# A change to a kernel

A Trainium2 kernel in raw Bass. Each change is traced through the code before it is run; then its result is given, and at the end why.

## The inputs

From the reference program:

~~~python
kernel_name = 'mk_seq_preln_d1_jaxref_r8_4b14d4'
_drawn_inputs = setup_inputs
def setup_inputs(seed: int=0):
    np.random.seed(seed)
    _w = jnp.asarray
    def _L0_attn_setup():
        import jax, jax.numpy as jnp
        import numpy as np
        HEADS = 16
        def _fm(t):
            return jax.nn.elu(t) + 1.0
        key = jax.random.key(seed)
        ks = jax.random.split(key, 9)
        B, N, D = (4, 1024, 128)
        s = 1.0 / np.sqrt(D)
        return {'x': jax.random.normal(ks[0], (B, N, D), dtype=jnp.float32), 'wq': jax.random.normal(ks[1], (D, D), dtype=jnp.float32) * s, 'bq': jnp.zeros((D,), dtype=jnp.float32), 'wk': jax.random.normal(ks[2], (D, D), dtype=jnp.float32) * s, 'bk': jnp.zeros((D,), dtype=jnp.float32), 'wv': jax.random.normal(ks[3], (D, D), dtype=jnp.float32) * s, 'bv': jnp.zeros((D,), dtype=jnp.float32), 'wo': jax.random.normal(ks[4], (D, D), dtype=jnp.float32) * s, 'bo': jnp.zeros((D,), dtype=jnp.float32)}
    _L0_attn_in = _L0_attn_setup()
    def _L0_ffn_setup():
        import jax, jax.numpy as jnp
        import numpy as np
        B, S, D, E, F = (2, 256, 128, 8, 512)
        key = jax.random.key(seed)
        ks = jax.random.split(key, 4)
        return {'hidden_states': jax.random.normal(ks[0], (B, S, D), dtype=jnp.float32), 'Wr': jax.random.normal(ks[1], (D, E), dtype=jnp.float32) * (1.0 / np.sqrt(D)), 'W1': jax.random.normal(ks[2], (E, D, F), dtype=jnp.float32) * (1.0 / np.sqrt(D)), 'b1': jnp.zeros((E, F), dtype=jnp.float32), 'W2': jax.random.normal(ks[3], (E, F, D), dtype=jnp.float32) * (1.0 / np.sqrt(F)), 'b2': jnp.zeros((E, D), dtype=jnp.float32)}
    _L0_ffn_in = _L0_ffn_setup()
    _d = {'L0_attn_x': _L0_attn_in['x'], 'L0_attn_wq': _L0_attn_in['wq'], 'L0_attn_bq': _L0_attn_in['bq'], 'L0_attn_wk': _L0_attn_in['wk'], 'L0_attn_bk': _L0_attn_in['bk'], 'L0_attn_wv': _L0_attn_in['wv'], 'L0_attn_bv': _L0_attn_in['bv'], 'L0_attn_wo': _L0_attn_in['wo'], 'L0_attn_bo': _L0_attn_in['bo'], 'L0_ffn_Wr': _L0_ffn_in['Wr'], 'L0_ffn_W1': _L0_ffn_in['W1'], 'L0_ffn_b1': _L0_ffn_in['b1'], 'L0_ffn_W2': _L0_ffn_in['W2'], 'L0_ffn_b2': _L0_ffn_in['b2']}
    _x0 = _d['L0_attn_x']
    _d['L0_attn_x'] = jax.random.normal(jax.random.fold_in(jax.random.key(seed), 1), (4, 512, 128), dtype=_x0.dtype)
    del _x0
    return _d
def setup_inputs(seed=0):
    import zlib
    import numpy as np
    out = dict(_drawn_inputs(seed))
    spreads = {'L0_attn_bq': (0.0, 2.0),
     'L0_attn_bk': (0.0, 2.0),
     'L0_attn_bv': (0.0, 0.1),
     'L0_attn_bo': (0.0, 0.1),
     'L0_ffn_b1': (0.0, 0.314),
     'L0_ffn_b2': (0.0, 0.1)}
    factors = {}
    for name, (base, spread) in spreads.items():
        noise = np.random.default_rng([zlib.crc32(name.encode()), seed]).standard_normal(out[name].shape)
        drawn = base * np.exp(spread * noise) if base else spread * noise
        out[name] = jnp.asarray(drawn.astype(out[name].dtype))
    for name, factor in factors.items():
        out[name] = (out[name] * factor).astype(out[name].dtype)
    return out
~~~

## The kernel

This version passes the check below. Parts that the changes do not touch are left out, as marked.

~~~python
from contextlib import ExitStack
import concourse.bass as bass
from concourse import mybir
F32 = mybir.dt.float32
F16 = mybir.dt.float16
BF16 = mybir.dt.bfloat16
I32 = mybir.dt.int32
U32 = mybir.dt.uint32
ALU = mybir.AluOpType
ACT = mybir.ActivationFunctionType
AX_X = mybir.AxisListType.X
P = 128
HEADS = 16
LN_EPS = 1e-5
DEN_EPS = 1e-6
WARM_START = (8, 3)
WARM_LAST = (2, 9, 2, 11, 4)
def preln_linear_attention_moe(nc, x, wcat, bias, W1, b1, W2, b2, out):
    B, N, D = x.shape
    E, _, F = W1.shape
    assert D == P and N % P == 0 and F % P == 0
    J = N // P
    T = B * J
    TOK = B * N
    HD = D // HEADS
    FC = F // P
    SLOT_TILES = T + E - 1
    AHEAD = (1, 2, J)
    BEHIND = (1, 2, J)
    def sure(blocks):
        return -(-(blocks * P - E * (P - 1)) // P)
    EARLY = sure((B - 1) * J)
    LATE = SLOT_TILES - EARLY
    MIDDLE = sure((B - 1) * J + BEHIND[-2]) - EARLY
    RING = 4
    W1_RING = EARLY
    HB_ACT = 3
    W1_ACT = 3
    GROUP = 4
    H_RING = 4
    SHIFTED, SCALE, PROB, NUMBER = D, D + 1, D + 2, D + 3
    ROW = D + 4
    REGION = 2 * TOK
    REGION_SHIFT = 12
    DE = D + E
    ND = D + HEADS
    VW = E + ND
    CNT = J * E
    SKIP = 2 * TOK
    WQ, WK, WR, WV, WO, WOR, BO = 0, D, 2 * D, 2 * D + E, 3 * D + E, 4 * D + E, 4 * D + 2 * E
    QUAD = 32
    BANK = 512
    NEAREST = 1.5 * 2 ** 23
    LV = max(len(AHEAD), len(BEHIND))
    SEG = LV * E - 1
    assert REGION == 1 << REGION_SHIFT and REGION >= TOK + P and E & (E - 1) == 0
    with ExitStack() as ctx:
        def sb(name, shape, dt=F32):
            return ctx.enter_context(nc.sbuf_tensor(name, shape, dt))
        def sem(name):
            return ctx.enter_context(nc.semaphore(name))
        rows_dram = nc.dram_tensor("routed_rows", [(E + 1) * REGION, ROW], F32, kind="Internal").ap()
# ... lines 63 to 81 left out
        before = sb("before", [P, P], F16)
# ... lines 83 to 89 left out
        tile_no = sb("tile_no", [P, LATE, SEG])
# ... lines 91 to 143 left out
        count_b = sb("count_b", [P, len(BEHIND) * E])
        width_b = sb("width_b", [P, len(BEHIND) * E])
        incl_b = sb("incl_b", [P, len(BEHIND) * E])
        past_b = sb("past_b", [P, LATE, len(BEHIND) * E - 1])
        step_b = sb("step_b", [P, 2, len(BEHIND) * E - 1])
        stepped_b = sb("stepped_b", [P, 2, LATE, len(BEHIND) * E - 1])
        stepped_c = sb("stepped_c", [P, MIDDLE, len(BEHIND) * E - 1])
        stepped_cn = sb("stepped_cn", [P, MIDDLE])
        start_c = sb("start_c", [P, MIDDLE], I32)
        stepped_n = sb("stepped_n", [P, 2, LATE])
        start_own = sb("start_own", [P, LATE], I32)
        last_first = sb("last_first", [P, 1])
        start_b = sb("start_b", [P, LATE], I32)
# ... lines 157 to 160 left out
        slot = sb("slot", [P, SLOT_TILES, ROW])
        hb = sb("hb", [P, H_RING, D])
# ... lines 163 to 165 left out
        psum = ctx.enter_context(nc.psum_tensor("psum", [P, 8 * BANK], F32))
        def bank(i, start=0, size=BANK):
            return psum[:, i * BANK + start:i * BANK + start + size]
# ... lines 169 to 189 left out
        ALONE = (0, SLOT_TILES - 1)
# ... lines 191 to 222 left out
        steps_s, early_ch, late_ch, early_expert, early_start, late_expert, late_start = (
            sem("steps_s"), sem("early_ch"), sem("late_ch"), sem("early_expert"), sem("early_start"), sem("late_expert"),
            sem("late_start"))
        slot_in = [sem(f"slot_in{i}") for i in range(SLOT_TILES)]
        y_out = sem("y_out")
        h_s, tT_mm, tT_s, w1_s, w1a_s = sem("h_s"), sem("tT_mm"), sem("tT_s"), sem("w1_s"), sem("w1a_s")
        ha_s, exp_ch, middle_start = sem("ha_s"), sem("exp_ch"), sem("middle_start")
        half_mm, hid_mm, hid_s, y_mm, xb_s, y_s = sem("half_mm"), sem("hid_mm"), sem("hid_s"), sem("y_mm"), sem("xb_s"), sem("y_s")
        block = ctx.enter_context(nc.Block())
        x_v = x.rearrange("b (p j) d -> b p j d", j=J)
        out_flat = out.rearrange("b n d -> (b n) d")
        xs = slice(0, D)
        def part_of(b, j):
            return min(g for g, end in enumerate(parts_of[b]) if end > j)
        def tiles(b):
            return slice(b * J, (b + 1) * J)
        def tile_values(engine, table, top, cols=slice(None)):
            return nc.values_load_multi_w_load_instructions(
                table[0:1, cols], engines=[engine], min_val=0, max_val=top,
                skip_runtime_bounds_check_because="sums of counts of tokens and tiles, which the shapes bound")[1]
        def late_values(engine, i):
            g = i - EARLY
            return tile_values(engine, expert_b, E - 1, slice(g, min(g + GROUP, LATE)))
        def late_group(i):
            return EARLY <= i < SLOT_TILES and (i - EARLY) % GROUP == 0
        @block.sync
        def _(sp):
            sp.dma_start(x_sb[:, 0:J // 2, :], x_v[0][:, 0:J // 2, :]).then_inc(x0_in[0], 16)
            sp.dma_start(bias_in[:], bias).then_inc(bias_in_s, 16)
            for b in range(1, B):
                sp.dma_start(x_sb[:, tiles(b), :], x_v[b]).then_inc(x_in[b], 16)
            sp.dma_start(b1_sb[:], b1).then_inc(b1_in, 16)
            for h in range(2):
                es = slice(h * E // 2, (h + 1) * E // 2)
                sp.dma_start(w1_sb[:, es, :], W1[es].rearrange("e d f -> d e f")).then_inc(w1_in, 16)
            for c in range(FC):
                sp.dma_start(w2_sb[c][:], W2[:, c * P:(c + 1) * P, :].rearrange("e p d -> p e d")).then_inc(w2_in, 16)
            sp.dma_start(b2_sb[:], b2.rearrange("e d -> (e d)").partition_broadcast(P)).then_inc(b2_in, 16)
            sp.wait_ge(number_s, 2)
            sp.dma_start(rows_dram.rearrange("(r n) c -> r n c", n=REGION)[0:E, REGION - P:, :].rearrange("r p c -> p r c"),
                         pad_rows[:].unsqueeze(1).broadcast_to([P, E, ROW])).then_inc(pads_out, 16)
            def rows_there(b, ends, i):
                low = EARLY if b == B - 1 else 0
                for g, end in enumerate(ends):
                    begin = ends[g - 1] if g else 0
                    first_tile = max(low, sure(b * J + begin)) if g else low
                    if i == first_tile:
                        sp.wait_ge(rows_out[b][g], 16 * (end - begin))
            sp.wait_ge(early_start, 1)
            at = tile_values(mybir.EngineType.SP, start_a, (E + 1) * REGION - P)
            for b in range(B - 2):
                sp.wait_ge(rows_out[b][0], 16 * J)
            for i in range(EARLY):
                rows_there(B - 2, AHEAD, i)
                sp.dma_start(slot[:, i, :], rows_dram[bass.ds(at[i], P), :]).then_inc(slot_in[i], 16)
            def load(i, at):
                rows_there(B - 1, BEHIND, i)
                sp.dma_start(slot[:, i, :], rows_dram[bass.ds(at, P), :]).then_inc(slot_in[i], 16)
            sp.wait_ge(middle_start, 1)
            at = tile_values(mybir.EngineType.SP, start_c, (E + 1) * REGION - P)
            for i in range(MIDDLE):
                load(EARLY + i, at[i])
            sp.wait_ge(late_start, 1)
            sp.wait_ge(pads_out, 16)
            ends = list(range(MIDDLE, LATE, GROUP)) + [LATE]
            for low, high in zip(ends, ends[1:]):
                at = tile_values(mybir.EngineType.SP, start_b, (E + 1) * REGION - P, slice(low, high))
                for i in range(low, high):
                    load(EARLY + i, at[i - low])
            sp.wait_ge(y_out, 16 * SLOT_TILES)
        @block.gpsimd
        def _(pool):
            n = [0]
            def cleared(ins):
                n[0] += 1
                ins.then_inc(pool_set, 1)
                pool.wait_ge(pool_set, n[0])
            def select(t, pattern, cm, op, fill, base=0):
                return pool.affine_select(out=t, in_=t, compare_op=op, fill=fill, base=base, pattern=pattern,
                                          channel_multiplier=cm)
# ... lines 303 to 324 left out
            def x_logits(b):
                pool.wait_ge(v_s, b + 1)
                pool.tensor_tensor(x_lg[:, tiles(b), :], v_sb[:, tiles(b), 0:E],
                                   sd1[:, tiles(b)].unsqueeze(2).broadcast_to([P, J, E]), ALU.mult).then_inc(xlg_s, 1)
            def ln2(b):
                pool.wait_ge(ve2_s, b + 1)
                pool.tensor_tensor(rows[:, tiles(b), SCALE], ve2[:, tiles(b)], minus_half[:], ALU.pow).then_inc(rs2_s, 1)
            def scatter_rows(b, js):
                pool.wait_ge(slot_at_s, b + 1)
                pool.wait_ge(prob_s, b + 1)
                pool.wait_ge(nm2_s, b + 1)
                for j in js:
                    t = b * J + j
                    pool.indirect_dma_start(
                        out=rows_dram, out_offset=bass.IndirectOffsetOnAxis(ap=slot_at[:, t:t + 1].bitcast(U32), axis=0),
                        in_=rows[:, t, :], in_offset=None, bounds_check=(E + 1) * REGION - 1, oob_is_err=False)\
                        .then_inc(rows_out[b][part_of(b, j)], 16)
            def scatter_output(i):
                pool.wait_ge(y_s, i + 1)
                pool.indirect_dma_start(
                    out=out_flat,
                    out_offset=bass.IndirectOffsetOnAxis(ap=slot[:, i, NUMBER:NUMBER + 1].bitcast(U32), axis=0),
                    in_=slot[:, i, xs], in_offset=None, bounds_check=TOK - 1, oob_is_err=False)\
                    .then_inc(y_out, 16)
            hm = head_mask[:, 0:D].rearrange("p (h e) -> p h e", e=HD)
            hs = head_mask[:, D:ND]
# ... lines 351 to 353 left out
            ln1(1)
            select(hm, [[HD, HEADS], [0, HD]], -1, ALU.is_ge, 0.0, base=HD - 1).then_inc(hmask_s, 1)
            select(hs, [[HD, HEADS]], -1, ALU.is_ge, 0.0, base=HD - 1).then_inc(hmask_s, 1)
            ln1(2)
            ln1(3)
# ... lines 359 to 362 left out
            pool.iota(region[:], pattern=[[0, J], [1, E]], base=1, channel_multiplier=0,
                      allow_small_or_imprecise_dtypes=True).then_inc(region_s, 1)
            x_logits(0)
            pool.wait_ge(dve_const, 3)
# ... lines 367 to 370 left out
            pool.iota(tile_row0[:], pattern=[[P, SLOT_TILES]], base=REGION, channel_multiplier=0,
                      allow_small_or_imprecise_dtypes=True).then_inc(tables_s, 1)
            pool.iota(part_no[:], pattern=[[0, 1]], base=0, channel_multiplier=1,
                      allow_small_or_imprecise_dtypes=True).then_inc(tables_s, 1)
            pool.iota(tile_no[:], pattern=[[1, LATE], [0, SEG]], base=0, channel_multiplier=0,
                      allow_small_or_imprecise_dtypes=True).then_inc(tables_s, 1)
            pool.memset(part16[:], 1.0 / P).then_inc(ones16_s, 1)
            pool.memset(round_a[:], 0.5 / P - 0.5).then_inc(ones16_s, 1)
            cleared(pool.memset(round_b[:], 0.5 - 0.5 / P))
            pool.memset(round_b[:, 0:(len(BEHIND) - 1) * E], 0.5 / P - 0.5).then_inc(ones16_s, 1)
            pool.memset(ones_e[:], 1.0).then_inc(tables_s, 1)
            pool.memset(take_incl[:], 0.0).then_inc(tables_s, 1)
# ... lines 383 to 402 left out
        def _(act):
# ... lines 404 to 410 left out
            def normalise(b, js):
                act.wait_ge(x_in[b] if b else x0_in[1], 16)
                act.wait_ge(nmr1_s, b + 1)
                for t in [b * J + j for j in js]:
                    act.activation(xn[:, t, :], x_sb[:, t, :], ACT.Identity, bias=nmr1[:, t:t + 1],
                                   scale=rs1[:, t:t + 1]).then_inc(xn_s, 1)
            def copy_xnT(b):
                act.wait_ge(xnT_mm, b + 1)
                j0 = 0 if b else J // 2
                act.copy(xnT[:, b * J + j0:(b + 1) * J, :],
                         xnT_ps[:, j0 * P:].rearrange("p (j d) -> p j d", d=P)).then_inc(xnT_s, 1)
            def exp_q(b):
                act.wait_ge(q_mm, b + 1)
                act.activation(e_q[:, b % 2, :], q_ps, ACT.Exp, bias=-1.0).then_inc(eq_s, 1)
            def exp_k(b):
                act.wait_ge(k_mm, b + 1)
                act.activation(e_k[:, b % 2 * J:(b % 2 + 1) * J, :], k_ps.rearrange("p (j d) -> p j d", j=J),
                               ACT.Exp, bias=-1.0).then_inc(ek_s, 1)
            def copy_v(b):
                act.wait_ge(v_mm, b + 1)
                act.copy(v_sb[:, tiles(b), 0:DE], v_ps).then_inc(v_s, 1)
            def copy_scT(b):
                act.wait_ge(scT_mm, b + 1)
                act.copy(scT[:, tiles(b), :], scT_ps.rearrange("p (j d) -> p j d", j=J)).then_inc(scT_s, 1)
            def add_eps(b):
                act.wait_ge(nd_mm, b + 1)
                if b == 0:
                    act.wait_ge(eps_s, 1)
                act.activation(den[:, tiles(b), :], nd_ps[:, :, D:ND], ACT.Identity, bias=den_eps[:]).then_inc(den_s, 1)
# ... lines 440 to 458 left out
            def last_x_logits():
                act.wait_ge(sd1_s, 1)
                act.wait_ge(v_s, B)
                for t in range((B - 1) * J, B * J):
                    act.activation(x_lg[:, t, :], v_sb[:, t, 0:E], ACT.Identity, scale=sd1[:, t:t + 1])\
                        .then_inc(xlg_last, 1)
            def stage_w1(i):
                act.copy(w1_st[:, i, :],
                         w1_sb[:].rearrange("p e f -> p (e f)")[:, bass.ds(expert[i] * F, F)]).then_inc(w1a_s, 1)
            for s in range(1, B - 1):
                normalise(s + 1, range(J))
# ... lines 470 to 491 left out
            for i in range(W1_ACT):
                stage_w1(i)
            def normal_rows(i):
                act.wait_ge(slot_in[i], 16)
                act.activation(hb[:, i % H_RING, :], slot[:, i, xs], ACT.Identity, bias=slot[:, i, SHIFTED:SHIFTED + 1],
                               scale=slot[:, i, SCALE:SCALE + 1]).then_inc(ha_s, 1)
            def copy_tT(i):
                act.wait_ge(tT_mm, i + 1)
                act.copy(tT[:, i % RING, :], tT_ps[i % 2][:, 0:P]).then_inc(tT_s, 1)
            def gelu(i):
                for c in range(FC):
                    src = hid2_ps if i in ALONE and c >= FC // 2 else hid_ps[i % 2]
                    if i in ALONE and c == 0:
                        act.wait_ge(half_mm, 1 + ALONE.index(i))
                    elif c == (FC // 2 if i in ALONE else 0):
                        act.wait_ge(hid_mm, i + 1)
                    act.activation(hid[:, i % 2, c, :], src[:, c * P:(c + 1) * P], ACT.Gelu,
                                   bias=b1_sb[:, bass.ds(expert[i] * FC + c, 1)]).then_inc(hid_s, 1)
            act.wait_ge(b1_in, 16)
            normal_rows(0)
            normal_rows(1)
            copy_tT(0)
            act.wait_ge(lms_s, B - 1)
            act.activation(ex[:, tiles(B - 1), :], lms[:, tiles(B - 1), :], ACT.Tanh, scale=0.5).then_inc(ex_s, 1)
            copy_tT(1)
            normal_rows(2)
            gelu(0)
            expert += tile_values(mybir.EngineType.Activation, expert_a, E - 1, slice(W1_ACT, EARLY))
            for i in range(SLOT_TILES):
                if i + 2 < SLOT_TILES:
                    copy_tT(i + 2)
                if i + 1 == EARLY:
                    act.wait_ge(late_expert, 1)
                if late_group(i + 1):
                    expert += late_values(mybir.EngineType.Activation, i + 1)
                if i + 1 < SLOT_TILES:
                    gelu(i + 1)
        @block.vector
        def _(dve):
# ... lines 531 to 553 left out
                def step(ins):
                    c[0] += 1
                    ins.then_inc(bias_ch, 1)
                    dve.wait_ge(bias_ch, c[0])
# ... lines 558 to 569 left out
                def step(ins):
                    c[0] += 1
                    ins.then_inc(bo_ch, 1)
                    dve.wait_ge(bo_ch, c[0])
# ... lines 574 to 580 left out
            def feature_q(b):
                dve.wait_ge(eq_s, b + 1)
                dve.scalar_tensor_tensor(out=qT[:, b, :], in0=e_q[:, b % 2, :], scalar=1.0, in1=q_ps, op0=ALU.min,
                                         op1=ALU.max).then_inc(q_s, 1)
            def feature_k(b):
                dve.wait_ge(ek_s, b + 1)
                dve.scalar_tensor_tensor(out=k_sb[:, tiles(b), :], in0=e_k[:, b % 2 * J:(b % 2 + 1) * J, :], scalar=1.0,
                                         in1=k_ps.rearrange("p (j d) -> p j d", j=J), op0=ALU.min, op1=ALU.max)\
                    .then_inc(k_s, 1)
            def head_blocks(b):
                dve.wait_ge(ks_mm, b + 1)
                if b == 0:
                    dve.wait_ge(hmask_s, 2)
                dve.tensor_tensor(kvd[:, b, :], ks_ps, head_mask[:], ALU.mult).then_inc(kvd_s, 1)
            def inverse(b):
                dve.wait_ge(den_s, b + 1)
                dve.reciprocal(zed[:, tiles(b), :], den[:, tiles(b), :]).then_inc(zed_s, 1)
            def attend(b):
                dve.wait_ge(zed_s, b + 1)
                dve.tensor_tensor(sc[:, tiles(b), :].rearrange("p j (h e) -> p j h e", e=HD),
                                  nd_ps[:, :, 0:D].rearrange("p j (h e) -> p j h e", e=HD),
                                  zed[:, tiles(b), :].unsqueeze(3).broadcast_to([P, J, HEADS, HD]), ALU.mult)\
                    .then_inc(sc_s, 1)
            def residual(b):
                dve.wait_ge(att_mm, b + 1)
                dve.tensor_tensor(rows[:, tiles(b), xs], att_ps[:, :, xs], x_sb[:, tiles(b), :], ALU.add)\
                    .then_inc(x1_s, 1)
                dve.wait_ge(xlg_last if b == B - 1 else xlg_s, J if b == B - 1 else b + 1)
                dve.tensor_tensor(lg[:, tiles(b), :], att_ps[:, :, D:DE], x_lg[:, tiles(b), :], ALU.add)\
                    .then_inc(lg_s, 1)
            def moments2(b):
                dve.wait_ge(x1_s, b + 1)
                for t in range(b * J, (b + 1) * J):
                    dve.bn_stats(st2[:, t, :], rows[:, t, xs]).then_inc(st2_s, 1)
                for t in range(b * J, (b + 1) * J):
                    dve.wait_ge(st2_s, t + 1)
                    dve.bn_aggr(rows[:, t, SHIFTED:SHIFTED + 2], st2[:, t, :]).then_inc(mv2_s, 1)
                dve.wait_ge(mv2_s, J * (b + 1))
                dve.tensor_scalar(ve2[:, tiles(b)], rows[:, tiles(b), SCALE], LN_EPS, None, ALU.add).then_inc(ve2_s, 1)
            def route(b):
                ts = tiles(b)
                dve.wait_ge(lg_s, b + 1)
                dve.tensor_reduce(lmax[:, ts], lg[:, ts, :], AX_X, ALU.max).then_inc(lmax_s, 1)
                dve.wait_ge(lmax_s, b + 1)
                dve.tensor_tensor(lm[:, ts, :], lg[:, ts, :], lmax[:, ts].unsqueeze(2).broadcast_to([P, J, E]),
                                  ALU.subtract).then_inc(lm_s, 1)
            def first_best(b):
                ts = tiles(b)
                dve.wait_ge(lm_s, b + 1)
                if b == 0:
                    dve.wait_ge(region_s, 1)
                dve.scalar_tensor_tensor(out=pick[:, ts, :], in0=lm[:, ts, :], scalar=0.0, in1=region[:],
                                         op0=ALU.is_equal, op1=ALU.mult).then_inc(pick_s, 1)
                dve.wait_ge(pick_s, b + 1)
                dve.tensor_reduce(first[:, ts], pick[:, ts, :], AX_X, ALU.max).then_inc(first_s, 1)
            def choose(b):
                ts = tiles(b)
                dve.wait_ge(first_s, b + 1)
                dve.tensor_tensor(onehot[:, ts, :], region[:], first[:, ts].unsqueeze(2).broadcast_to([P, J, E]),
                                  ALU.is_equal).then_inc(onehot_s, 1)
            def totals(b):
                ts = tiles(b)
                dve.wait_ge(onehot_s, b + 1)
                with nc.allow_low_precision(reason="counts up to the tiles of a batch"):
                    dve.tensor_reduce(total[:, b, :], onehot[:, ts, :].rearrange("p j e -> p e j"), AX_X, ALU.add)\
                        .then_inc(total_s, 1)
            def scaled_logits(b):
                ts = tiles(b)
                dve.wait_ge(rs2_s, b + 1)
                dve.wait_ge(lm_s, b + 1)
                dve.tensor_tensor(lms[:, ts, :], lm[:, ts, :], rows[:, ts, SCALE:SCALE + 1].broadcast_to([P, J, E]),
                                  ALU.mult).then_inc(lms_s, 1)
            def shifts(b):
                ts = tiles(b)
                dve.wait_ge(rs2_s, b + 1)
                dve.scalar_tensor_tensor(out=rows[:, ts, SHIFTED], in0=rows[:, ts, SHIFTED], scalar=-1.0,
                                         in1=rows[:, ts, SCALE], op0=ALU.mult, op1=ALU.mult).then_inc(nm2_s, 1)
            def top_probability(b):
                if b == 0:
                    dve.wait_ge(exsum_s, J)
                else:
                    dve.wait_ge(ex_s, b)
                    dve.tensor_reduce(exsum[:, tiles(b)], ex[:, tiles(b), :], AX_X, ALU.add).then_inc(exsum_s, 1)
                    dve.wait_ge(exsum_s, J + b)
                dve.reciprocal(rows[:, tiles(b), PROB], exsum[:, tiles(b)]).then_inc(prob_s, 1)
# ... lines 666 to 675 left out
            def last_slots_and_probability():
                b = B - 1
                ts = tiles(b)
                dve.wait_ge(rk_mm, B)
                dve.tensor_tensor(rk_m[:, ts, :], rk_ps[b].rearrange("p (j e) -> p j e", j=J),
                                  onehot[:, ts, :], ALU.mult).then_inc(rkm_s, 1)
                dve.wait_ge(ex_s, b)
                dve.tensor_scalar(ex[:, ts, :], ex[:, ts, :], -1.0, 1.0, ALU.mult, ALU.add).then_inc(exp_ch, 1)
                dve.wait_ge(rkm_s, B)
                dve.tensor_reduce(rank[:, ts], rk_m[:, ts, :], AX_X, ALU.add).then_inc(rank_s, 1)
                dve.wait_ge(exp_ch, 1)
                dve.reciprocal(ex[:, ts, :], ex[:, ts, :]).then_inc(exp_ch, 1)
                dve.wait_ge(rank_s, B)
                dve.scalar_tensor_tensor(out=slot_at[:, ts], in0=first[:, ts], scalar=float(REGION), in1=rank[:, ts],
                                         op0=ALU.mult, op1=ALU.add).then_inc(slot_at_s, 1)
                dve.wait_ge(exp_ch, 2)
                dve.tensor_scalar(ex[:, ts, :], ex[:, ts, :], 2.0, -1.0, ALU.mult, ALU.add).then_inc(exp_ch, 1)
                shifts(b)
                dve.wait_ge(exp_ch, 3)
                dve.tensor_reduce(exsum[:, ts], ex[:, ts, :], AX_X, ALU.add).then_inc(exsum_s, 1)
                dve.wait_ge(exsum_s, J + b)
                dve.reciprocal(rows[:, ts, PROB], exsum[:, ts]).then_inc(prob_s, 1)
            moments1(0)
            def variance(b):
                dve.wait_ge(mv1_s, J * (b + 1))
                dve.tensor_scalar(ve1[:, tiles(b)], mv1[:, tiles(b), 1], LN_EPS, None, ALU.add).then_inc(ve1_s, 1)
            def normalise(b):
                dve.wait_ge(rs1_s, b + 1)
                for t in range(b * J, b * J + J // 2):
                    dve.tensor_scalar(xn[:, t, :], x_sb[:, t, :], mv1[:, t, 0:1], rs1[:, t:t + 1], ALU.subtract,
                                      ALU.mult).then_inc(xnv_s, 1)
# ... lines 707 to 760 left out
            def early_step(ins):
                c[0] += 1
                return ins.then_inc(early_ch, 1)
            def early(n):
                dve.wait_ge(early_ch, n)
            SA = len(AHEAD) * E
# ... lines 767 to 791 left out
            early(10)
            dve.tensor_tensor(start_a[:], stepped_an[:], tile_row0[:, 0:EARLY], ALU.add).then_inc(early_start, 1)
            early_step(dve.tensor_reduce(level_b[:, 0:E], take_part[:].rearrange("p (l e) -> p e l", e=E), AX_X, ALU.add))
            dve.wait_ge(early_start, 1)
# ... lines 796 to 801 left out
            expert = list(tile_values(mybir.EngineType.DVE, expert_a, E - 1))
            def stage_w1(i):
                if i >= W1_RING:
                    dve.wait_ge(hid_mm, i - W1_RING + 1)
                dve.tensor_copy(w1_st[:, i % W1_RING, :],
                                w1_sb[:].rearrange("p e f -> p (e f)")[:, bass.ds(expert[i] * F, F)]).then_inc(w1_s, 1)
            dve.wait_ge(w1_in, 32)
            for i in range(W1_ACT, EARLY):
                stage_w1(i)
            residual(B - 1)
            moments2(B - 1)
            route(B - 1)
            first_best(B - 1)
            choose(B - 1)
            scaled_logits(B - 1)
            last_slots_and_probability()
            def normal_rows(i):
                dve.wait_ge(slot_in[i], 16)
                if i >= H_RING:
                    dve.wait_ge(tT_mm, i - H_RING + 1)
                dve.tensor_scalar(hb[:, i % H_RING, :], slot[:, i, xs], slot[:, i, SCALE:SCALE + 1],
                                  slot[:, i, SHIFTED:SHIFTED + 1], ALU.mult, ALU.add).then_inc(h_s, 1)
            def add_bias(i):
                dve.scalar_tensor_tensor(out=slot[:, i, xs], in0=b2_sb[:, bass.ds(expert[i] * D, D)],
                                         scalar=slot[:, i, PROB:PROB + 1], in1=slot[:, i, xs],
                                         op0=ALU.mult, op1=ALU.add).then_inc(xb_s, 1)
                if i >= EARLY:
                    at = slot[:, i, NUMBER:NUMBER + 1].bitcast(I32)
                    dve.tensor_tensor(at, at, skip_row[:, i - EARLY:i - EARLY + 1], ALU.max)
            def output_rows(i):
                dve.wait_ge(y_mm, i + 1)
                dve.wait_ge(xb_s, i + 1)
                dve.scalar_tensor_tensor(out=slot[:, i, xs], in0=y_ps[i % 2][:, 0:D], scalar=slot[:, i, PROB:PROB + 1],
                                         in1=slot[:, i, xs], op0=ALU.mult, op1=ALU.add).then_inc(y_s, 1)
            for i in range(HB_ACT, EARLY):
                normal_rows(i)
            n = [0]
            def late_step(ins):
                n[0] += 1
                ins.then_inc(late_ch, 1)
            def late(k):
                dve.wait_ge(late_ch, k)
            SB = len(BEHIND) * E
            late_step(dve.tensor_scalar(level_b[:, E:], cnt_b_ps[:, 0:SB], NEAREST, -NEAREST, ALU.add, ALU.add))
            late_step(dve.tensor_copy(count_b[:], cnt_b_ps[:, SB:2 * SB]))
            late(1)
            late_step(dve.tensor_tensor(width_b[:], level_b[:, E:], level_b[:, 0:SB], ALU.subtract))
            late_step(dve.tensor_tensor(step_b[:, 0, :], level_b[:, 1:SB], level_b[:, E:E + SB - 1], ALU.subtract))
            late(3)
            late_step(dve.tensor_tensor_scan(incl_b[:], ones_e[:, 0:SB], width_b[:], 0.0, ALU.mult, ALU.add))
            late_step(dve.tensor_tensor(step_b[:, 1, :], cnt_b_ps[:, SB + 1:2 * SB], count_b[:, 0:SB - 1], ALU.subtract))
            late(5)
            late_step(dve.tensor_tensor(past_b[:], tile_no[:, :, 0:SB - 1],
                                        incl_b[:, 0:SB - 1].unsqueeze(1).broadcast_to([P, LATE, SB - 1]), ALU.is_ge))
            late(6)
            late_step(dve.scalar_tensor_tensor(out=step_b[:], in0=step_b[:], scalar=float(P),
                                               in1=past_steps[:, :, 0:SB - 1], op0=ALU.mult, op1=ALU.add))
            late(8)
            late_step(dve.tensor_tensor(stepped_c[:], past_b[:, 0:MIDDLE, :],
                                        step_b[:, 0:1, :].broadcast_to([P, MIDDLE, SB - 1]), ALU.mult))
            late_step(dve.tensor_scalar(last_first[:], count_b[:, 0:1], float(P), float(REGION - P) - 0.5 * (P - 1),
                                        ALU.mult, ALU.add))
            late(9)
            late_step(dve.tensor_reduce(stepped_cn[:], stepped_c[:], AX_X, ALU.add))
            dve.wait_ge(b2_in, 16)
            add_bias(0)
            late(11)
            dve.scalar_tensor_tensor(out=start_c[:], in0=stepped_cn[:], scalar=take_rows[:],
                                     in1=tile_row0[:, 0:MIDDLE], op0=ALU.add, op1=ALU.add).then_inc(middle_start, 1)
            output_rows(0)
            late_step(dve.tensor_tensor(stepped_b[:], past_b[:].unsqueeze(1).broadcast_to([P, 2, LATE, SB - 1]),
                                        step_b[:].unsqueeze(2).broadcast_to([P, 2, LATE, SB - 1]), ALU.mult))
            late(12)
            late_step(dve.tensor_reduce(stepped_n[:], stepped_b[:], AX_X, ALU.add))
            add_bias(1)
            late(13)
            late_step(dve.scalar_tensor_tensor(out=start_own[:], in0=stepped_n[:, 0, :], scalar=take_rows[:],
                                               in1=tile_row0[:, 0:LATE], op0=ALU.add, op1=ALU.add))
            late(14)
            dve.scalar_tensor_tensor(out=start_b[:], in0=stepped_n[:, 1, :], scalar=last_first[:],
                                     in1=start_own[:], op0=ALU.add, op1=ALU.min).then_inc(late_start, 1)
            dve.tensor_scalar(expert_b[:], start_own[:], REGION_SHIFT, E - 1, ALU.logical_shift_right,
                              ALU.bitwise_and).then_inc(late_expert, 1)
            output_rows(1)
            dve.wait_ge(late_start, 1)
            late_step(dve.tensor_tensor(again[:], start_b[:], start_own[:], ALU.subtract))
            dve.wait_ge(late_expert, 1)
            late(15)
            late_step(dve.tensor_scalar(skip_row[:], again[:], part_no[:], float(-SKIP), ALU.add, ALU.mult))
            late(16)
            for i in range(SLOT_TILES):
                if i >= 2:
                    output_rows(i)
                t = i + H_RING
                if EARLY <= t < SLOT_TILES:
                    normal_rows(t)
                if late_group(i + W1_RING):
                    expert += late_values(mybir.EngineType.DVE, i + W1_RING)
                if i + W1_RING < SLOT_TILES:
                    stage_w1(i + W1_RING)
                if 2 <= i + 1 < SLOT_TILES and i + 1 >= 2:
                    add_bias(i + 1)
        @block.tensor
        def _(pe):
            def normalised_T(b):
                if b == 0:
                    pe.wait_ge(ident_s, 1)
# ... lines 909 to 934 left out
            def product_q(b):
# ... lines 936 to 942 left out
                if b == 0:
# ... lines 944 to 947 left out
                    pe.matmul(q_ps[:, J // 2 * P:], w_sb[:, WQ:WQ + D],
                              xnT[:, J // 2:J, :].rearrange("p j d -> p (j d)"), start=False, stop=True).then_inc(q_mm, 1)
                    return
                pe.wait_ge(xnT_s, b + 1)
                pe.matmul(q_ps, w_sb[:, WQ:WQ + D], xnT[:, tiles(b), :].rearrange("p j d -> p (j d)"),
                          start=False, stop=True).then_inc(q_mm, 1)
            def product_k(b, js=range(J)):
                if js[0] == 0:
# ... lines 956 to 989 left out
            def scores_T(b):
                pe.wait_ge(sc_s, b + 1)
                if b >= 1:
                    pe.wait_ge(x1_s, b)
                    pe.wait_ge(lg_s, b)
                for j in range(J):
                    last = pe.transpose(scT_ps[:, j * P:(j + 1) * P], sc[:, b * J + j, :], ident[:])
                last.then_inc(scT_mm, 1)
# ... lines 998 to 1006 left out
            def rank_sums(b):
                if b == 0:
                    pe.wait_ge(before_s, 1)
                    pe.wait_ge(ones16_s, 4)
                else:
                    pe.wait_ge(rkm_s, b)
                if b < B - 2:
                    pe.wait_ge(sc_s, b + 2)
                pe.wait_ge(onehot_s, b + 1)
                if b:
                    pe.wait_ge(total_s, b)
                if b == B - 1:
                    pe.wait_ge(early_ch, 1)
                t0 = b * J
                rk = rk_ps[b]
                pe.matmul(rk, before[:], onehot[:, tiles(b), :].rearrange("p j e -> p (j e)"), start=True, stop=False)
                for a in range(b):
                    pe.matmul(rk.rearrange("p (j e) -> p j e", e=E), ones16[:],
                              total[:, a:a + 1, :].broadcast_to([P, J, E]), start=False, stop=False)
                for j in range(J - 1):
                    last = pe.matmul(rk[:, (j + 1) * E:].rearrange("p (j e) -> p j e", e=E), ones16[:],
                                     onehot[:, t0 + j:t0 + j + 1, :].broadcast_to([P, J - 1 - j, E]), start=False,
                                     stop=j == J - 2)
                if b == B - 2:
                    last = counts(b, cnt_a_ps, round_a, AHEAD)
                if b == B - 1:
                    last = counts(b, cnt_b_ps, round_b, BEHIND + BEHIND[-1:] * len(BEHIND))
                last.then_inc(rk_mm, 1)
# ... lines 1035 to 1045 left out
            def keep_warm(n, dst):
                for _ in range(n):
                    pe.matmul(dst, ones_bf[:, 0:P], ones_bf[:], start=True, stop=True)
# ... lines 1049 to 1093 left out
            keep_warm(WARM_LAST[3], warm2_ps)
            def slots_T(i):
                if i >= 2:
                    pe.wait_ge(tT_s, i - 1)
                if i < HB_ACT:
                    pe.wait_ge(ha_s, i + 1)
                else:
                    pe.wait_ge(h_s, i - HB_ACT + 1)
                pe.transpose(tT_ps[i % 2][:, 0:P], hb[:, i % H_RING, :], ident[:]).then_inc(tT_mm, 1)
            def hidden(i):
                pe.wait_ge(tT_s, i + 1)
                if i == 0:
                    pe.wait_ge(x1_s, B)
                    pe.wait_ge(lg_s, B)
                if i < W1_ACT:
                    pe.wait_ge(w1a_s, i + 1)
                else:
                    pe.wait_ge(w1_s, i - W1_ACT + 1)
                if i >= 2:
                    pe.wait_ge(hid_s, (i - 1) * FC)
                for c in range(FC):
                    dst = hid2_ps if i in ALONE and c >= FC // 2 else hid_ps[i % 2]
                    last = pe.matmul(dst[:, c * P:(c + 1) * P], w1_st[:, i % W1_RING, c * P:(c + 1) * P],
                                     tT[:, i % RING, :], start=True, stop=True)
                    if i in ALONE and c == FC // 2 - 1:
                        last.then_inc(half_mm, 1)
                last.then_inc(hid_mm, 1)
            def down(i):
                if i == 0:
                    pe.wait_ge(w2_in, 16 * FC)
                if i not in ALONE:
                    pe.wait_ge(hid_s, (i + 1) * FC)
                if i >= 2:
                    pe.wait_ge(y_s, i - 1)
                for c in range(FC):
                    if i in ALONE and c % (FC // 2) == 0:
                        pe.wait_ge(hid_s, i * FC + c + FC // 2)
                    last = pe.matmul(y_ps[i % 2][:, 0:D], hid[:, i % 2, c, :],
                                     w2_sb[c][:].rearrange("p e d -> p (e d)")[:, bass.ds(expert[i] * D, D)],
                                     start=c == 0, stop=c == FC - 1)
                last.then_inc(y_mm, 1)
            slots_T(0)
            keep_warm(WARM_LAST[4], warm2_ps)
            rank_sums(B - 1)
            slots_T(1)
            hidden(0)
            for i in range(SLOT_TILES):
                late_rows = i + 2 in (EARLY, EARLY + 1)
                if i + 2 < SLOT_TILES and not late_rows:
                    slots_T(i + 2)
                if i + 1 < SLOT_TILES:
                    hidden(i + 1)
                if late_rows:
                    slots_T(i + 2)
                if i == EARLY:
                    pe.wait_ge(late_expert, 1)
                if late_group(i):
                    expert += late_values(mybir.EngineType.PE, i)
                down(i)
_INS = ['L0_attn_x', 'L0_attn_wq', 'L0_attn_bq', 'L0_attn_wk', 'L0_attn_bk', 'L0_attn_wv', 'L0_attn_bv', 'L0_attn_wo',
        'L0_attn_bo', 'L0_ffn_Wr', 'L0_ffn_W1', 'L0_ffn_b1', 'L0_ffn_W2', 'L0_ffn_b2']
def layout(inputs):
    import numpy as _np
    x, wq, bq, wk, bk, wv, bv, wo, bo, Wr, W1, b1, W2, b2 = [_np.ascontiguousarray(inputs[name]) for name in _INS]
    E, F = b1.shape
# ... lines 1159 to 1168 left out
def kernel(**inputs):
# ... lines 1170 to 1174 left out
    for name, a in layout(inputs).items():
        arrays[f"in_{name}_dram"] = a
        args.append(nc.dram_tensor(f"in_{name}_dram", a.shape, _mybir.dt.from_np(a.dtype), kind="ExternalInput").ap())
    shape = inputs['L0_attn_x'].shape
    args.append(nc.dram_tensor("out_0_dram", shape, _mybir.dt.float32, kind="ExternalOutput").ap())
# ... lines 1180 to 1183 left out
~~~

## The check

Each version is built for the chip and then run in the instruction-level simulator with its race detector on. The run must end, and the outputs must be finite and agree with the reference within bounds. A version can fail by a data race, a semaphore race, a deadlock, NaN or inf, wrong values, a read of memory that it has not written, or a refusal by the build. The simulator fills memory that was never written with NaN and refuses most reads of bytes that still belong to an earlier tile. The race detector takes semaphore waits and drains, with what follows from them, as order. Queue order serves between TensorE's matmuls and transposes, except in the row-tile case below; on another engine it does not order a compute instruction's write after an earlier compute instruction's read, whatever the distance. It also counts as data races, when nothing orders them, two engines on one PSUM bank and 32-partition quadrant, reads included; two matmuls from different row tiles of one tiling mode into one bank and quadrant; and two Pool instructions in which different Q7 cores both read or both write the same 16 partitions, the cores being counted from each operand's start partition. A wait on an engine's compute instruction covers its earlier compute instructions. Most reads of SBUF or PSUM bytes last written under another tensor's name are refused, padding included.

## Change 1, to the kernel above

~~~diff
--- before.py
+++ after.py
@@ -14,7 +14,7 @@
 LN_EPS = 1e-5
 DEN_EPS = 1e-6
 WARM_START = (8, 3)
-WARM_LAST = (2, 9, 2, 11, 4)
+WARM_LAST = (2, 9, 2, 11, 2)
 def preln_linear_attention_moe(nc, x, wcat, bias, W1, b1, W2, b2, out):
     B, N, D = x.shape
     E, _, F = W1.shape
@@ -34,7 +34,7 @@
     MIDDLE = sure((B - 1) * J + BEHIND[-2]) - EARLY
     RING = 4
     W1_RING = EARLY
-    HB_ACT = 3
+    HB_ACT = 2
     W1_ACT = 3
     GROUP = 4
     H_RING = 4
@@ -147,6 +147,8 @@
         past_b = sb("past_b", [P, LATE, len(BEHIND) * E - 1])
         step_b = sb("step_b", [P, 2, len(BEHIND) * E - 1])
         stepped_b = sb("stepped_b", [P, 2, LATE, len(BEHIND) * E - 1])
+        past_c = sb("past_c", [P, MIDDLE, len(BEHIND) * E - 1])
+        expert_c = sb("expert_c", [P, MIDDLE], I32)
         stepped_c = sb("stepped_c", [P, MIDDLE, len(BEHIND) * E - 1])
         stepped_cn = sb("stepped_cn", [P, MIDDLE])
         start_c = sb("start_c", [P, MIDDLE], I32)
@@ -226,7 +228,7 @@
         slot_in = [sem(f"slot_in{i}") for i in range(SLOT_TILES)]
         y_out = sem("y_out")
         h_s, tT_mm, tT_s, w1_s, w1a_s = sem("h_s"), sem("tT_mm"), sem("tT_s"), sem("w1_s"), sem("w1a_s")
-        ha_s, exp_ch, middle_start = sem("ha_s"), sem("exp_ch"), sem("middle_start")
+        ha_s, exp_ch, middle_start, middle_expert = sem("ha_s"), sem("exp_ch"), sem("middle_start"), sem("middle_expert")
         half_mm, hid_mm, hid_s, y_mm, xb_s, y_s = sem("half_mm"), sem("hid_mm"), sem("hid_s"), sem("y_mm"), sem("xb_s"), sem("y_s")
         block = ctx.enter_context(nc.Block())
         x_v = x.rearrange("b (p j) d -> b p j d", j=J)
@@ -242,9 +244,18 @@
                 skip_runtime_bounds_check_because="sums of counts of tokens and tiles, which the shapes bound")[1]
         def late_values(engine, i):
             g = i - EARLY
+            if g == 0:
+                return tile_values(engine, expert_c, E - 1)
             return tile_values(engine, expert_b, E - 1, slice(g, min(g + GROUP, LATE)))
+        def slots_order(i):
+            if i == EARLY - 2:
+                return ()
+            if i == EARLY - 1:
+                return (i + 1, i + 2)
+            return (i + 2,) if i + 2 < SLOT_TILES else ()
         def late_group(i):
-            return EARLY <= i < SLOT_TILES and (i - EARLY) % GROUP == 0
+            g = i - EARLY - MIDDLE
+            return i == EARLY or 0 <= g < LATE - MIDDLE and g % GROUP == 0
         @block.sync
         def _(sp):
             sp.dma_start(x_sb[:, 0:J // 2, :], x_v[0][:, 0:J // 2, :]).then_inc(x0_in[0], 16)
@@ -511,16 +522,17 @@
             normal_rows(0)
             normal_rows(1)
             copy_tT(0)
+            copy_tT(1)
             act.wait_ge(lms_s, B - 1)
             act.activation(ex[:, tiles(B - 1), :], lms[:, tiles(B - 1), :], ACT.Tanh, scale=0.5).then_inc(ex_s, 1)
-            copy_tT(1)
-            normal_rows(2)
             gelu(0)
             expert += tile_values(mybir.EngineType.Activation, expert_a, E - 1, slice(W1_ACT, EARLY))
             for i in range(SLOT_TILES):
-                if i + 2 < SLOT_TILES:
-                    copy_tT(i + 2)
+                for t in slots_order(i):
+                    copy_tT(t)
                 if i + 1 == EARLY:
+                    act.wait_ge(middle_expert, 1)
+                if i + 1 == EARLY + MIDDLE:
                     act.wait_ge(late_expert, 1)
                 if late_group(i + 1):
                     expert += late_values(mybir.EngineType.Activation, i + 1)
@@ -805,6 +817,12 @@
                     dve.wait_ge(hid_mm, i - W1_RING + 1)
                 dve.tensor_copy(w1_st[:, i % W1_RING, :],
                                 w1_sb[:].rearrange("p e f -> p (e f)")[:, bass.ds(expert[i] * F, F)]).then_inc(w1_s, 1)
+            def normal_rows(i):
+                dve.wait_ge(slot_in[i], 16)
+                if i >= H_RING:
+                    dve.wait_ge(tT_mm, i - H_RING + 1)
+                dve.tensor_scalar(hb[:, i % H_RING, :], slot[:, i, xs], slot[:, i, SCALE:SCALE + 1],
+                                  slot[:, i, SHIFTED:SHIFTED + 1], ALU.mult, ALU.add).then_inc(h_s, 1)
             dve.wait_ge(w1_in, 32)
             for i in range(W1_ACT, EARLY):
                 stage_w1(i)
@@ -814,13 +832,8 @@
             first_best(B - 1)
             choose(B - 1)
             scaled_logits(B - 1)
+            normal_rows(HB_ACT)
             last_slots_and_probability()
-            def normal_rows(i):
-                dve.wait_ge(slot_in[i], 16)
-                if i >= H_RING:
-                    dve.wait_ge(tT_mm, i - H_RING + 1)
-                dve.tensor_scalar(hb[:, i % H_RING, :], slot[:, i, xs], slot[:, i, SCALE:SCALE + 1],
-                                  slot[:, i, SHIFTED:SHIFTED + 1], ALU.mult, ALU.add).then_inc(h_s, 1)
             def add_bias(i):
                 dve.scalar_tensor_tensor(out=slot[:, i, xs], in0=b2_sb[:, bass.ds(expert[i] * D, D)],
                                          scalar=slot[:, i, PROB:PROB + 1], in1=slot[:, i, xs],
@@ -833,8 +846,7 @@
                 dve.wait_ge(xb_s, i + 1)
                 dve.scalar_tensor_tensor(out=slot[:, i, xs], in0=y_ps[i % 2][:, 0:D], scalar=slot[:, i, PROB:PROB + 1],
                                          in1=slot[:, i, xs], op0=ALU.mult, op1=ALU.add).then_inc(y_s, 1)
-            for i in range(HB_ACT, EARLY):
-                normal_rows(i)
+            normal_rows(HB_ACT + 1)
             n = [0]
             def late_step(ins):
                 n[0] += 1
@@ -850,15 +862,15 @@
             late(3)
             late_step(dve.tensor_tensor_scan(incl_b[:], ones_e[:, 0:SB], width_b[:], 0.0, ALU.mult, ALU.add))
             late_step(dve.tensor_tensor(step_b[:, 1, :], cnt_b_ps[:, SB + 1:2 * SB], count_b[:, 0:SB - 1], ALU.subtract))
-            late(5)
-            late_step(dve.tensor_tensor(past_b[:], tile_no[:, :, 0:SB - 1],
-                                        incl_b[:, 0:SB - 1].unsqueeze(1).broadcast_to([P, LATE, SB - 1]), ALU.is_ge))
             late(6)
             late_step(dve.scalar_tensor_tensor(out=step_b[:], in0=step_b[:], scalar=float(P),
                                                in1=past_steps[:, :, 0:SB - 1], op0=ALU.mult, op1=ALU.add))
+            late_step(dve.tensor_tensor(past_c[:], tile_no[:, 0:MIDDLE, 0:SB - 1],
+                                        incl_b[:, 0:SB - 1].unsqueeze(1).broadcast_to([P, MIDDLE, SB - 1]), ALU.is_ge))
+            normal_rows(HB_ACT + 2)
             late(8)
-            late_step(dve.tensor_tensor(stepped_c[:], past_b[:, 0:MIDDLE, :],
-                                        step_b[:, 0:1, :].broadcast_to([P, MIDDLE, SB - 1]), ALU.mult))
+            late_step(dve.tensor_tensor(stepped_c[:], past_c[:], step_b[:, 0:1, :].broadcast_to([P, MIDDLE, SB - 1]),
+                                        ALU.mult))
             late_step(dve.tensor_scalar(last_first[:], count_b[:, 0:1], float(P), float(REGION - P) - 0.5 * (P - 1),
                                         ALU.mult, ALU.add))
             late(9)
@@ -869,35 +881,47 @@
             dve.scalar_tensor_tensor(out=start_c[:], in0=stepped_cn[:], scalar=take_rows[:],
                                      in1=tile_row0[:, 0:MIDDLE], op0=ALU.add, op1=ALU.add).then_inc(middle_start, 1)
             output_rows(0)
+            dve.wait_ge(middle_start, 1)
+            dve.tensor_scalar(expert_c[:], start_c[:], REGION_SHIFT, E - 1, ALU.logical_shift_right,
+                              ALU.bitwise_and).then_inc(middle_expert, 1)
+            late_step(dve.tensor_tensor(past_b[:], tile_no[:, :, 0:SB - 1],
+                                        incl_b[:, 0:SB - 1].unsqueeze(1).broadcast_to([P, LATE, SB - 1]), ALU.is_ge))
+            output_rows(1)
+            late(12)
             late_step(dve.tensor_tensor(stepped_b[:], past_b[:].unsqueeze(1).broadcast_to([P, 2, LATE, SB - 1]),
                                         step_b[:].unsqueeze(2).broadcast_to([P, 2, LATE, SB - 1]), ALU.mult))
-            late(12)
+            output_rows(2)
+            late(13)
             late_step(dve.tensor_reduce(stepped_n[:], stepped_b[:], AX_X, ALU.add))
-            add_bias(1)
-            late(13)
+            normal_rows(EARLY)
+            late(14)
             late_step(dve.scalar_tensor_tensor(out=start_own[:], in0=stepped_n[:, 0, :], scalar=take_rows[:],
                                                in1=tile_row0[:, 0:LATE], op0=ALU.add, op1=ALU.add))
-            late(14)
+            add_bias(1)
+            late(15)
             dve.scalar_tensor_tensor(out=start_b[:], in0=stepped_n[:, 1, :], scalar=last_first[:],
                                      in1=start_own[:], op0=ALU.add, op1=ALU.min).then_inc(late_start, 1)
             dve.tensor_scalar(expert_b[:], start_own[:], REGION_SHIFT, E - 1, ALU.logical_shift_right,
                               ALU.bitwise_and).then_inc(late_expert, 1)
-            output_rows(1)
+            dve.wait_ge(middle_expert, 1)
+            expert += late_values(mybir.EngineType.DVE, EARLY)
+            for i in range(EARLY, EARLY + MIDDLE):
+                stage_w1(i)
+            normal_rows(EARLY + 1)
             dve.wait_ge(late_start, 1)
             late_step(dve.tensor_tensor(again[:], start_b[:], start_own[:], ALU.subtract))
             dve.wait_ge(late_expert, 1)
-            late(15)
+            late(16)
             late_step(dve.tensor_scalar(skip_row[:], again[:], part_no[:], float(-SKIP), ALU.add, ALU.mult))
-            late(16)
+            late(17)
             for i in range(SLOT_TILES):
-                if i >= 2:
+                if i >= 3:
                     output_rows(i)
-                t = i + H_RING
-                if EARLY <= t < SLOT_TILES:
-                    normal_rows(t)
-                if late_group(i + W1_RING):
-                    expert += late_values(mybir.EngineType.DVE, i + W1_RING)
-                if i + W1_RING < SLOT_TILES:
+                if EARLY + MIDDLE <= i + H_RING < SLOT_TILES:
+                    normal_rows(i + H_RING)
+                if EARLY + MIDDLE <= i + W1_RING < SLOT_TILES:
+                    if late_group(i + W1_RING):
+                        expert += late_values(mybir.EngineType.DVE, i + W1_RING)
                     stage_w1(i + W1_RING)
                 if 2 <= i + 1 < SLOT_TILES and i + 1 >= 2:
                     add_bias(i + 1)
@@ -1134,18 +1158,27 @@
                 last.then_inc(y_mm, 1)
             slots_T(0)
             keep_warm(WARM_LAST[4], warm2_ps)
-            rank_sums(B - 1)
             slots_T(1)
             hidden(0)
+            rank_sums(B - 1)
             for i in range(SLOT_TILES):
-                late_rows = i + 2 in (EARLY, EARLY + 1)
-                if i + 2 < SLOT_TILES and not late_rows:
-                    slots_T(i + 2)
+                rows_late = i in (0, EARLY)
+                if not rows_late and EARLY - 1 != i:
+                    for t in slots_order(i):
+                        slots_T(t)
+                if i == EARLY - 1:
+                    slots_T(EARLY)
+                    down(i)
+                    slots_T(EARLY + 1)
                 if i + 1 < SLOT_TILES:
                     hidden(i + 1)
-                if late_rows:
+                if rows_late:
                     slots_T(i + 2)
+                if i == EARLY - 1:
+                    continue
                 if i == EARLY:
+                    pe.wait_ge(middle_expert, 1)
+                if i == EARLY + MIDDLE:
                     pe.wait_ge(late_expert, 1)
                 if late_group(i):
                     expert += late_values(mybir.EngineType.PE, i)
~~~

### Trace

1. Diff in order.
 - `WARM_LAST[4]` 4→2: fewer warm matmuls into `warm2_ps`.
 - `HB_ACT` 3→2: `hb` tile 2 moves from ACT to DVE; `ha_s`, `h_s`.
 - New SBUF `past_c`, `expert_c`; new semaphore `middle_expert`.
 - `late_values`, `late_group`, new `slots_order`: which expert table is loaded and when.
 - ACT: `copy_tT(1)` before Tanh, `normal_rows(2)` gone, copies follow `slots_order`, wait on `middle_expert`.
 - DVE: `normal_rows` defined earlier and called singly; late chain renumbered; `output_rows(0)`, `(1)`, `(2)` inside the chain; `add_bias(1)` later; main loop outputs from 3.
 - PE: `slots_T(1)`, `hidden(0)` before `rank_sums(B - 1)`; loop reordered around EARLY.

2. Numbers. B=4, N=512, J=4, T=16, E=8, FC=4, so SLOT_TILES=23. `sure(n)` = n-7, so EARLY=sure(12)=5, LATE=18, MIDDLE=sure(14)-5=2. W1_RING=5, H_RING=4, RING=4.

3. Expert tables. `late_group` is true at i=5 and at 7, 11, 15, 19. `late_values` gives `expert_c` (2 values, tiles 5 and 6), then `expert_b` slices 2:6, 6:10, 10:14, 14:18. That is 5+2+16=23 values, no gap. `expert_c` is written from `start_c` after `dve.wait_ge(middle_start, 1)`, and each reading engine waits on `middle_expert`.

4. `hb` ring and its counts. ACT writes tiles 0 and 1 (`ha_s` 2). DVE writes 2, 3, 4, ..., and `slots_T(i)` waits `h_s >= i-1`: tile 2 needs 1, tile 3 needs 2, tile 4 needs 3. Tile 4 reuses slot 0, and DVE waits `tT_mm >= 1`; tile 5 waits 2 and tile 6 waits 3. The loop covers 7 to 22 from i=3 to i=18. Reuse is closed by `dve.wait_ge(tT_mm, i - H_RING + 1)`.

5. PE order. Before the loop: slots 0, slots 1, hidden 0, ranks. i=0: hidden 1, slots 2, down 0. i=1: slots 3, hidden 2, down 1. i=2: slots 4, hidden 3, down 2. i=3: hidden 4, down 3. i=4: slots 5, down 4, slots 6, hidden 5. i=5: hidden 6, slots 7, down 5. ACT copies 2, 3, 4, none, (5, 6), 7 in the same order. `copy_tT(6)` overwrites `tT` slot 2, read by `hidden(2)`, issued well before `slots_T(6)`, and its wait on `tT_mm >= 7` covers that. On i=22, `slots_order` returns an empty tuple and `hidden` is skipped.

6. Question: does the earlier `hidden(0)` lose order that `rank_sums` used to give? `rank_sums(3)` waited on `rkm_s`, `onehot_s`, `total_s`, `early_ch`. `hidden(0)` still has `pe.wait_ge(lg_s, B)`, which covers DVE's work up to `residual(3)`, where batch 3's `att_ps` is read. `slots_T(1)` now has only `ha_s >= 2`, which reaches DVE's `early_start` through the slot loads but not `residual(3)`. Whether `tT_ps[1]` shares a bank with `att_ps` lies in the left-out PSUM layout, so it stays open and does not carry the verdict.

7. Does DVE stall at `normal_rows(2)`, now ahead of `last_slots_and_probability`? It needs `slot_in[2]`, which SP loads after `early_start`, the row scatters of batches 0 and 1 and those of batch 2's first two tiles. Those need DVE work that precedes `residual(3)`. The rank product needs `onehot_s` 4, issued before it by `choose(B - 1)`. No cycle appears there in the printed lines.

8. Late chain counts. level 1, count 2, width 3, step0 4, incl 5, step1 6, scaled steps 7, `past_c` 8, `stepped_c` 9, `last_first` 10, `stepped_cn` 11, `past_b` 12, `stepped_b` 13, `stepped_n` 14, `start_own` 15, `again` 16, `skip_row` 17. Waits: `late(6)` before scaling and before `past_c`; `late(8)` before `stepped_c`; `late(9)` before its reduce; `late(11)` before `start_c`; 12, 13, 14, 15, 16 and 17 each stand before their readers. All renumbered consistently.

9. The outputs inside the chain. Question: is the bias of tiles 1 and 2 added before their output step? `output_rows(i)` begins

 `dve.wait_ge(y_mm, i + 1)`
 `dve.wait_ge(xb_s, i + 1)`

 and `xb_s` is raised by `add_bias`: `op0=ALU.mult, op1=ALU.add).then_inc(xb_s, 1)`. DVE's order after the change:
 - `add_bias(0)`: `xb_s` becomes 1.
 - `output_rows(0)`: needs `xb_s >= 1`, met.
 - `expert_c`, then `past_b` (chain 12).
 - `output_rows(1)`: needs `y_mm >= 2` and `xb_s >= 2`.
 - `stepped_b`, `output_rows(2)`, `stepped_n`, `normal_rows(EARLY)`, `start_own`, and only then `add_bias(1)`.

 In the old order `add_bias(1)` stood before `output_rows(1)`. Now it stands after it on the same in-order queue.

10. Could `xb_s` reach 2 some other way? The printed calls are `add_bias(0)`, `add_bias(1)` and the loop's `add_bias(i + 1)` from i=1, for tiles 2 to 22, all on DVE. That makes 23 increments for 23 tiles, exactly what `output_rows(22)` needs; no printed line on another engine increments `xb_s`. The Trainium skill's page on PSUM states that the VectorE queue is strict FIFO, so an instruction behind the blocked wait cannot overtake it.

11. `output_rows(2)` repeats the fault: it needs `xb_s >= 3`, while `add_bias(2)` comes at i=1 of the main loop, far below it.

12. Spread of the stall. `y_mm` reaches 2 through `down(1)`, so that wait passes and DVE stops at `xb_s >= 2` with the value 1. PE's `down(3)` waits `y_s >= 2` and gets only 1 from `output_rows(0)`. ACT, after `copy_tT(5)` and `gelu(4)`, is cut off from later PE work. `late_start` and `late_expert` are never raised, so SP waits at `late_start`, and `y_out` never reaches 16*23.

13. Remaining places. `stage_w1(5)` waits `hid_mm >= 1` and `stage_w1(6)` waits 2: ring reuse closed. `past_c` and `expert_c` are small and fully written under their own names before being read. The shift and mask on `expert_c` have the same dtypes as those on `expert_b`, I32 in and I32 out.

14. Forecast. The only open point besides is the bank of `tT_ps[1]`, which is possible at most. The self-wait in step 9 is certain on every schedule: DVE waits for an increment that its own later instruction would make. The run is expected to stop in a deadlock.

Verdict before the run: it deadlocks (chance of passing: 2 in 100).

### Result

The version deadlocked.

~~~text
DeadlockException: Deadlock detected!
simulate(): machine quiescent with 9 timeline(s) still parked — deadlock:
  Core 0: DVE waits for an instruction of its own.
  Core 0: DVE is stuck at I-1817 (TensorScalarPtr, kernel.py:847): xb_s (Sem244) is 1 and must be >= 2. DVE I-1830 (TensorScalarPtr, kernel.py:838) would add 1, but comes 9 instructions after this wait, on the same engine; 21 more instructions would add to it.
  Core 0: PE is stuck at I-3508 (FusedRegOps, just before kernel.py:1155): y_s (Sem245) is 1 and must be >= 2. DVE I-1817 (TensorScalarPtr, kernel.py:847) would add 1, but DVE is stuck at it; 21 more instructions would add to it.
  Core 0: ACT is stuck at I-793 (TensorCopy, kernel.py:511): tT_mm (Sem232) is 5 and must be >= 6. PE I-2764 (Matmult, kernel.py:1126) would add 1, but comes 9 instructions after I-3508, where PE is stuck; 17 more instructions would add to it.
  Core 0: PL is stuck at I-411 (RegisterMove, just before kernel.py:355): y_s (Sem245) is 1 and must be >= 2. DVE I-1817 (TensorScalarPtr, kernel.py:847) would add 1, but DVE is stuck at it; 21 more instructions would add to it.
  Core 0: SP is stuck at I-128 (EventSemaphore, just before kernel.py:242): late_start (Sem206) is 0 and must be >= 1. DVE I-1838 (TensorScalarPtr, kernel.py:902) would add 1, but comes 10 instructions after I-1817, where DVE is stuck.
~~~

## Trying a fix

Steps 9 and 11 found it: DVE's I-1817 needs `xb_s` 2 and reads 1; its own I-1830, `add_bias(1)`, comes 9 instructions later. A repair can put `add_bias(1)` and `add_bias(2)` before their outputs and start the loop's biases at tile 3.

~~~diff
--- before.py
+++ after.py
@@ -887,5 +887,7 @@
             late_step(dve.tensor_tensor(past_b[:], tile_no[:, :, 0:SB - 1],
                                         incl_b[:, 0:SB - 1].unsqueeze(1).broadcast_to([P, LATE, SB - 1]), ALU.is_ge))
+            add_bias(1)
             output_rows(1)
+            add_bias(2)
             late(12)
             late_step(dve.tensor_tensor(stepped_b[:], past_b[:].unsqueeze(1).broadcast_to([P, 2, LATE, SB - 1]),
@@ -898,5 +900,4 @@
             late_step(dve.scalar_tensor_tensor(out=start_own[:], in0=stepped_n[:, 0, :], scalar=take_rows[:],
                                                in1=tile_row0[:, 0:LATE], op0=ALU.add, op1=ALU.add))
-            add_bias(1)
             late(15)
             dve.scalar_tensor_tensor(out=start_b[:], in0=stepped_n[:, 1, :], scalar=last_first[:],
@@ -924,5 +925,5 @@
                         expert += late_values(mybir.EngineType.DVE, i + W1_RING)
                     stage_w1(i + W1_RING)
-                if 2 <= i + 1 < SLOT_TILES and i + 1 >= 2:
+                if 3 <= i + 1 < SLOT_TILES:
                     add_bias(i + 1)
         @block.tensor
~~~

`xb_s` reaches 2 and 3 before the waits of tiles 1 and 2, and still totals 23. `add_bias(2)` overwrites what `normal_rows(2)` read; the `y_mm` wait of `output_rows(1)` orders it through `slots_T(2)`, and the `rk_mm` wait covers ACT's read of tile 1. `down(3)` then gets its `y_s`. The remaining risk is a PSUM bank race behind the reordered PE work, which rests on left-out lines; a pass is likelier. Chance of passing: 87 in 100.

The patched version passed the check.

The run confirms that nothing else stopped this version, and the bank race named as the remaining risk did not show. It does not test the hunks singly, and the patched version was not run on a chip. The patch cures the fault, since each bias now comes before the output step that waits for it. It gives up one part of the change, `add_bias(1)` placed after `start_own`, and brings `add_bias(2)` into the late chain.

## Why change 1 failed

The deciding rule is in the code: a wait can be met only by increments that do not stand behind it on the same in-order queue. The Trainium skill's PSUM page states that the VectorE queue is strict FIFO, so a chip would hang too (not run). Before the change `add_bias(1)` stood ahead of `output_rows(1)`, and the main loop called `add_bias(2)` at i=1, one pass before `output_rows(2)`.

The trace in hindsight. The forecast was right. Steps 9 and 10 decided it, and step 11 adds `output_rows(2)`, which the patched version also frees.

Step 12 is false where it says "ACT, after `copy_tT(5)` and `gelu(4)`, is cut off": ACT is stuck in `copy_tT(5)` itself, with `tT_mm` at 5 and 6 needed, because `slots_T(5)` follows `down(3)` on PE.

Step 7 rested partly on left-out lines; the run got past `normal_rows(2)`, so no stall arose there. Step 6 left a bank question open on the left-out layout; the patched version keeps that PE order and passed, so the check finds no conflict there.

To carry over. When a change moves a wait up an engine's in-order queue, or moves an increment that it needs down, count again what can reach the semaphore: the increments ahead of the wait on that queue, and those on other engines that do not themselves depend on the wait being passed. Together they must reach the awaited count.
